# A change to a kernel

A Trainium2 kernel in Tile for eight cores. Each change is traced through the code before it is run; then its result is given, and at the end why.

## The inputs

From the reference program:

~~~python
kernel_name = 'mk_macaron_d1_jaxref_r8_89667c'
~~~

The reference program's inputs, by name, type and shape, before any split over the cores:

~~~text
L0_attn_hidden_states: bfloat16 [2, 2048, 256]
L0_attn_residual: bfloat16 [2, 256, 256]
L0_attn_W_in: bfloat16 [256, 1344]
L0_attn_conv_w: bfloat16 [768, 4]
L0_attn_conv_b: bfloat16 [768]
L0_attn_A_log: bfloat16 [64]
L0_attn_D: bfloat16 [64]
L0_attn_dt_bias: bfloat16 [64]
L0_attn_norm_w: bfloat16 [512]
L0_attn_W_out: bfloat16 [512, 256]
L0_attn_mup_vector: bfloat16 [1344]
L0_ffn_w1: bfloat16 [704, 256]
L0_ffn_w2: bfloat16 [704, 256]
L0_ffn_w3: bfloat16 [256, 704]
~~~

## The kernel

This version passes the check below.

~~~python
import numpy as np
import ml_dtypes
import concourse.tile as tile
import concourse.bass as bass
from concourse import mybir
ACT = mybir.ActivationFunctionType
OP = mybir.AluOpType
BF = mybir.dt.bfloat16
F32 = mybir.dt.float32
AX = mybir.AxisListType
NT = 4
HT = [128] * 5 + [64]
LN_EPS = 1e-5
def input_shard_spec():
    return {}
def _consts():
    r = np.arange(128)
    R, M = r[:, None], r[None, :]
    blkR, blkM = R // 32, M // 32
    cols = []
    ident = (R == M)
    cols += [ident, -1.0 * ident]
    cols.append(M == (R % 8) * 16 + R // 8)
    for i in (1, 2, 3):
        cols.append((R > M) & (R < 32 * i))
    cols.append(R > M)
    cols.append((blkR == blkM) & (R <= M))
    cols.append(R <= M)
    cols.append(np.ones((128, 128)))
    cols.append(blkR < blkM)
    cols.append((R % 32) <= np.arange(32)[None, :])
    for t in range(32):
        cols.append((blkR == blkM) & (R > M) & (R % 32 <= t))
    return np.concatenate([np.asarray(c, np.float32) for c in cols], axis=1).astype(ml_dtypes.bfloat16)
def kernel(tc, ins, outs):
    nc = tc.nc
    g = {k.replace("L0_attn_", "").replace("L0_ffn_", ""): v for k, v in ins.items()}
    out = outs[0]
    cn = _consts()
    NCC = cn.shape[1]
    cdram = nc.inline_tensor(cn, name="kconst")
    msk = np.zeros((8, 4), np.float32)
    for c in range(8):
        for i in (1, 2, 3):
            msk[c, i - 1] = 1.0 if (c % 4) >= i else 0.0
    zdram = nc.inline_tensor(np.zeros((1, 8192), ml_dtypes.bfloat16), name="kzero")
    mdram = nc.inline_tensor(msk, name="kmask")
    x_flat = g["hidden_states"][:, :, :].rearrange("b t d -> (b t) d")
    from contextlib import ExitStack
    es = ExitStack()
    with es:
        sb = es.enter_context(tc.sbuf_pool(name="sb", bufs=1))
        wk = es.enter_context(tc.sbuf_pool(name="wk", bufs=2))
        pff = es.enter_context(tc.psum_pool(name="pff", bufs=3))
        ptp = es.enter_context(tc.psum_pool(name="ptp", bufs=2))
        pmm = es.enter_context(tc.psum_pool(name="pmm", bufs=3))
        def FF(shape):
            return pff.tile(shape, F32, name="ff")
        def TP(shape):
            return ptp.tile(shape, F32, name="tp")
        def MM(shape):
            return pmm.tile(shape, F32, name="mm")
        nc.scalar.preload_act_table_set("silu_and_others")
        pid = nc.gpsimd.partition_id()
        warm = sb.tile([128, 512], BF, name="warm")
        nc.vector.memset(warm[:], 0.0)
        pwarm = FF([128, 512])
        for i in range(15):
            nc.tensor.matmul(pwarm[:], warm[:, 0:128], warm[:], start=True, stop=True)
        w1 = sb.tile([128, 6, 256], BF, name="w1")
        w2 = sb.tile([128, 6, 256], BF, name="w2")
        w3 = sb.tile([128, 2, 704], BF, name="w3")
        for w in (w1, w2):
            nc.gpsimd.memset(w[64:128, 5, :], 0.0)
        xt = sb.tile([128, NT, 256], BF, name="xt")
        xh = sb.tile([3, 256], BF, name="xh")
        cst = sb.tile([128, NCC], BF, name="cst")
        NC0 = 1440
        dma = nc.sync.dma_start
        dma(out=w1[:, 0:5, :], in_=g["w1"][0:640, :].rearrange("(i p) d -> p i d", p=128))
        dma(out=w1[0:64, 5, :], in_=g["w1"][640:704, :])
        nc.scalar.dma_start(out=w2[:, 0:5, :], in_=g["w2"][0:640, :].rearrange("(i p) d -> p i d", p=128))
        nc.scalar.dma_start(out=w2[0:64, 5, :], in_=g["w2"][640:704, :])
        dma(out=cst[:, 0:384], in_=cdram[:, 0:384])
        nc.gpsimd.dma_start(out=xt[:], in_=x_flat[bass.ds(pid * 512, 512), :].rearrange("(j p) d -> p j d", p=128))
        dma(out=w3[:], in_=g["w3"][:, :].rearrange("(k p) h -> p k h", p=128))
        nc.gpsimd.dma_start(out=xh[:], in_=x_flat[bass.ds((pid * 512 + 4093) % 4096, 3), :])
        m4 = sb.tile([128, 4], F32, name="m4")
        nc.gpsimd.dma_start(out=m4[:], in_=mdram[bass.ds(pid, 1), :].to_broadcast([128, 4]))
        wi = sb.tile([128, 2, 1344], BF, name="wi")
        cb = sb.tile([128, 46], BF, name="cb")
        dma(out=cb[:, 10:34], in_=g["conv_w"][:, :].rearrange("(i p) k -> p i k", p=128))
        dma(out=wi[:], in_=g["W_in"][:, :].rearrange("(k p) c -> p k c", p=128))
        dma(out=cb[:, 0:10], in_=g["mup_vector"][0:1280].rearrange("(i p) -> p i", p=128))
        dma(out=cb[:, 34:36], in_=g["conv_b"][512:768].rearrange("(i p) -> p i", p=128))
        dma(out=cb[:, 36:40], in_=g["norm_w"][:].rearrange("(i p) -> p i", p=128))
        dma(out=cb[0:64, 40:41], in_=g["mup_vector"][1280:1344].unsqueeze(1))
        dma(out=cb[0:64, 41:42], in_=g["dt_bias"][:].unsqueeze(1))
        dma(out=cb[0:64, 42:43], in_=g["A_log"][:].unsqueeze(1))
        rows = sb.tile([1, 512], BF, name="rows")
        dma(out=rows[:], in_=g["conv_b"][0:512].unsqueeze(0))
        dma(out=cst[:, 384:NC0], in_=cdram[:, 384:NC0])
        dvec = sb.tile([128, 64], BF, name="dvec")
        dma(out=dvec[:], in_=g["D"][:].unsqueeze(0).to_broadcast([128, 64]))
        wo = sb.tile([128, 4, 256], BF, name="wo")
        wosrc = g["W_out"][:, :].rearrange("(h4 hg q) d -> q hg h4 d", h4=4, q=8)
        for q in range(8):
            dma(out=wo[16 * q:16 * q + 16, :, :], in_=wosrc[q])
        dma(out=cst[:, NC0:], in_=cdram[:, NC0:])
        def C(i, n=1):
            return cst[:, 128 * i:128 * (i + n)]
        ident, nident, PM = C(0), C(1), C(2)
        MX, ME, MB, MT, ONES, MOFF = [C(3), C(4), C(5)], C(6), C(7), C(8), C(9), C(10)
        TRI = cst[:, 1408:1440]
        MD = [cst[:, 1440 + 128 * t:1568 + 128 * t] for t in range(32)]
        ones32 = sb.tile([128, 128], F32, name="ones32")
        nc.vector.memset(ones32[:], 1.0)
        accs = sb.tile([128, 5], F32, name="accs")
        nc.vector.memset(accs[:], 0.0)
        mhalf = sb.tile([128, 4], F32, name="mhalf")
        nc.vector.memset(mhalf[:], -0.5)
        def keep_busy(rhs, n):
            pk = MM([128, 512])
            for _ in range(n):
                nc.tensor.matmul(pk[:, 0:rhs.shape[-1]], ident, rhs, start=True, stop=True)
        def lnorm(src, n, dst):
            st = wk.tile([128, 6], F32, name="lnst", bufs=5)
            mv = wk.tile([128, 2], F32, name="lnmv", bufs=5)
            rs = wk.tile([128, 1], F32, name="lnrs", bufs=5)
            nc.vector.bn_stats(st[0:n, :], src)
            nc.vector.bn_aggr(mv[0:n, :], st[0:n, :])
            nc.vector.tensor_scalar(rs[0:n, :], mv[0:n, 1:2], LN_EPS, None, OP.add)
            with tc.high_priority():
                nc.gpsimd.tensor_tensor(rs[0:n, :], rs[0:n, :], mhalf[0:n, 0:1], OP.pow)
            nc.vector.tensor_scalar(dst, src, mv[0:n, 0:1], rs[0:n, :], OP.subtract, OP.mult)
        def c4(ap):
            return ap.rearrange("p (h4 q hg) -> p h4 q hg", h4=4, q=8)
        def n4(ap):
            return ap.rearrange("p (h4 hg q) -> p h4 q hg", h4=4, q=8)
        def lnT(j, src, dstT, off, P):
            xn = wk.tile([128, 256], BF, name="xn", bufs=4)
            lnorm(src, 128, xn[:])
            pt = P([128, 2, 128])
            for k in range(2):
                nc.tensor.matmul(pt[:, k, :], xn[:, 128 * k:128 * k + 128], ident, start=True, stop=True)
            nc.scalar.copy(dstT[:, :, off + 128 * j:off + 128 * j + 128], pt[:])
        thr = sb.tile([128, 3, 2], F32, name="thr")
        qq = sb.tile([128, 6, 1536], BF, name="qq", tag="big")
        qa = [qq[:, i, :] for i in range(3)]
        qb = [qq[:, 3 + i, :] for i in range(3)]
        w1f = w1[:].rearrange("p a b -> p (a b)")
        w2f = w2[:].rearrange("p a b -> p (a b)")
        w3f = w3[:].rearrange("p a b -> p (a b)")
        def thresholds(i, acc):
            gp = MM([128, 1])
            for n, a in enumerate(acc):
                nc.tensor.matmul(gp[:], ones32[:], accs[:, a:a + 1], start=(n == 0), stop=(n == len(acc) - 1))
            sc = 0.5 / (704.0 * 256.0)
            nc.vector.tensor_scalar(thr[:, i, 0:1], gp[:], sc, 0.5e-8, OP.mult, OP.add)
            nc.vector.tensor_scalar(thr[:, i, 1:2], gp[:], -sc, -0.5e-8, OP.mult, OP.add)
        def quant(i, flat, n):
            a, b = qa[i], qb[i]
            nc.vector.tensor_scalar(a[:, 0:n], flat, thr[:, i, 0:1], None, OP.is_gt)
            nc.vector.tensor_scalar(b[:, 0:n], flat, thr[:, i, 1:2], None, OP.is_lt)
            return a, b
        w1T = sb.tile([128, 2, 704], BF, name="w1T")
        w2T = sb.tile([128, 2, 704], BF, name="w2T")
        w3T = sb.tile([128, 6, 256], BF, name="w3T")
        xnT = sb.tile([128, 2, 515], BF, name="xnT")
        def t12(a, b, dst):
            a3 = a.rearrange("p (i d) -> p i d", d=256)
            b3 = b.rearrange("p (i d) -> p i d", d=256)
            for k in range(2):
                pts = [FF([128, 512]), FF([128, 512])]
                for i in range(6):
                    o = pts[i // 4][:, 128 * (i % 4):128 * (i % 4) + HT[i]]
                    n = HT[i]
                    nc.tensor.matmul(o, a3[0:n, i, 128 * k:128 * k + 128], ident[0:n, 0:n], start=True, stop=False)
                    nc.tensor.matmul(o, b3[0:n, i, 128 * k:128 * k + 128], nident[0:n, 0:n], start=False, stop=True)
                nc.scalar.copy(dst[:, k, 0:512], pts[0][:])
                nc.scalar.copy(dst[:, k, 512:704], pts[1][:, 0:192])
        st0 = sb.tile([128, NT, 6], F32, name="st0")
        mv0 = sb.tile([128, NT, 2], F32, name="mv0")
        rs0 = sb.tile([128, NT], F32, name="rs0")
        junk = wk.tile([128, 1536], BF, name="junk", bufs=1)
        def xn1(j):
            xn = wk.tile([128, 256], BF, name="xn", bufs=4)
            nc.vector.tensor_scalar(xn[:], xt[:, j, :], mv0[:, j, 0:1], rs0[:, j:j + 1], OP.subtract, OP.mult)
            pt = TP([128, 2, 128])
            for k in range(2):
                nc.tensor.matmul(pt[:, k, :], xn[:, 128 * k:128 * k + 128], ident, start=True, stop=True)
            nc.scalar.copy(xnT[:, :, 3 + 128 * j:131 + 128 * j], pt[:])
        with tc.manual_schedule(engines={mybir.EngineType.DVE, mybir.EngineType.Activation, mybir.EngineType.Pool}):
            nc.scalar.activation(junk[:, 0:768], w1f[:, 0:768], ACT.Abs, accum_out=accs[:, 0:1])
            nc.vector.tensor_reduce(accs[:, 1:2], w1f[:, 768:1536], AX.X, OP.add, apply_absolute_value=True)
            nc.scalar.activation(junk[:, 0:768], w2f[:, 0:768], ACT.Abs, accum_out=accs[:, 2:3])
            nc.vector.tensor_reduce(accs[:, 3:4], w2f[:, 768:1536], AX.X, OP.add, apply_absolute_value=True)
            nc.scalar.activation(junk[:, 0:1408], w3f, ACT.Abs, accum_out=accs[:, 4:5])
            thresholds(0, [0, 1])
            keep_busy(xt[:, 0, :], 10)
            a, b = quant(0, w1f, 1536)
            t12(a, b, w1T)
            for j in range(NT):
                nc.vector.bn_stats(st0[:, j, :], xt[:, j, :])
            for j in range(NT):
                nc.vector.bn_aggr(mv0[:, j, :], st0[:, j, :])
            nc.vector.tensor_scalar(rs0[:], mv0[:, :, 1], LN_EPS, None, OP.add)
            nc.gpsimd.tensor_tensor(rs0[:], rs0[:], mhalf[:], OP.pow)
            thresholds(1, [2, 3])
            a, b = quant(1, w2f, 1536)
            xn1(0)
            xn1(1)
            t12(a, b, w2T)
            thresholds(2, [4])
            a, b = quant(2, w3f, 1408)
            xn1(2)
            xn1(3)
            xnh = wk.tile([3, 256], BF, name="xnh", bufs=1)
            lnorm(xh[:], 3, xnh[:])
            pt = TP([128, 2, 128])
            for k in range(2):
                nc.tensor.matmul(pt[:, k, 0:3], xnh[:, 128 * k:128 * k + 128], ident[0:3, 0:3], start=True, stop=True)
            nc.scalar.copy(xnT[:, :, 0:3], pt[:, :, 0:3])
            colh = sb.tile([64, 3], F32, name="colh")
            nc.gpsimd.tensor_copy(colh[:], cb[0:64, 40:43])
            ebase = sb.tile([64, 1], F32, name="ebase")
            nc.gpsimd.memset(ebase[:], float(np.e))
            expa = sb.tile([64, 1], F32, name="expa")
            nc.gpsimd.tensor_tensor(expa[:], ebase[:], colh[:, 2:3], OP.pow)
            wz = sb.tile([128, 2, 512], BF, name="wz")
            for k in range(2):
                nc.gpsimd.tensor_copy(c4(wz[:, k, :]), n4(wi[:, k, 0:512]))
            cbr = sb.tile([128, 512], BF, name="cbr")
            nc.vector.memset(cbr[:], 0.0)
            nc.gpsimd.tensor_copy(c4(cbr[0:1, :]), n4(rows[:]))
        def ffn(xT, off, hg, hf, mid=None):
            cs = 256 * hf
            for i in range(6):
                if mid and i == 2:
                    mid()
                n = HT[i]
                pb = FF([128, 2, 256])
                for q, wT in ((0, w1T), (1, w2T)):
                    for k in range(2):
                        nc.tensor.matmul(pb[0:n, q, :], wT[:, k, 128 * i:128 * i + n],
                                         xT[:, k, off + cs:off + cs + 256], start=(k == 0), stop=(k == 1))
                th = wk.tile([128, 256], BF, name="th", bufs=4)
                nc.scalar.activation(th[0:n, :], pb[0:n, 0, :], ACT.Tanh, scale=0.5)
                nc.vector.scalar_tensor_tensor(hg[0:n, i, cs:cs + 256], th[0:n, :], 1.0, pb[0:n, 1, :], OP.add, OP.mult)
        def down(hg, cs, m):
            po = MM([128, 256])
            for i in range(6):
                n = HT[i]
                nc.tensor.matmul(po[0:m, :], hg[0:n, i, cs:cs + m], w3T[0:n, i, :], start=(i == 0), stop=(i == 5))
            return po
        def w3_transposes():
            a3 = a[:, 0:1408].rearrange("p (k h) -> p k h", k=2)
            b3 = b[:, 0:1408].rearrange("p (k h) -> p k h", k=2)
            for i2 in range(3):
                pt = MM([128, 2, 256])
                for ii in range(2):
                    i = 2 * i2 + ii
                    n = HT[i]
                    for k in range(2):
                        o = pt[0:n, ii, 128 * k:128 * k + 128]
                        nc.tensor.matmul(o, a3[:, k, 128 * i:128 * i + n], ident, start=True, stop=False)
                        nc.tensor.matmul(o, b3[:, k, 128 * i:128 * i + n], nident, start=False, stop=True)
                if i2 < 2:
                    nc.scalar.copy(w3T[:, 2 * i2:2 * i2 + 2, :], pt[:])
                else:
                    nc.scalar.copy(w3T[:, 4, :], pt[:, 0, :])
                    nc.scalar.copy(w3T[0:64, 5, :], pt[0:64, 1, :])
        hg = sb.tile([128, 6, 515], BF, name="hg")
        x1 = sb.tile([128, NT, 256], F32, name="x1")
        x2T = sb.tile([128, 2, 515], BF, name="x2T")
        def down1(j):
            po = down(hg, 128 * j, 128)
            nc.vector.scalar_tensor_tensor(x1[:, j, :], po[:], 0.25, xt[:, j, :], OP.mult, OP.add)
            lnT(j, x1[:, j, :], x2T, 3, TP)
        ffn(xnT, 3, hg, 0, w3_transposes)
        down1(0)
        down1(1)
        phh = MM([128, 2, 6, 3])
        for q, wT in ((0, w1T), (1, w2T)):
            for i in range(6):
                n = HT[i]
                for k in range(2):
                    nc.tensor.matmul(phh[0:n, q, i, :], wT[:, k, 128 * i:128 * i + n], xnT[:, k, 0:3],
                                     start=(k == 0), stop=(k == 1))
        thh = wk.tile([128, 6, 3], BF, name="thh", bufs=1)
        for p0, p1, i0, i1 in ((0, 128, 0, 5), (0, 64, 5, 6)):
            nc.scalar.activation(thh[p0:p1, i0:i1, :], phh[p0:p1, 0, i0:i1, :], ACT.Tanh, scale=0.5)
            nc.vector.scalar_tensor_tensor(hg[p0:p1, i0:i1, 512:515], thh[p0:p1, i0:i1, :], 1.0, phh[p0:p1, 1, i0:i1, :], OP.add, OP.mult)
        poh = down(hg, 512, 3)
        x1h = wk.tile([3, 256], F32, name="x1h", bufs=1)
        nc.vector.scalar_tensor_tensor(x1h[:], poh[0:3, :], 0.25, xh[:], OP.mult, OP.add)
        xnh2 = wk.tile([3, 256], BF, name="xnh2", bufs=1)
        lnorm(x1h[:], 3, xnh2[:])
        nc.vector.tensor_scalar(xnh2[:], xnh2[:], m4[0:3, 0:1], None, OP.mult)
        pt = TP([128, 2, 128])
        for k in range(2):
            nc.tensor.matmul(pt[:, k, 0:3], xnh2[:, 128 * k:128 * k + 128], ident[0:3, 0:3], start=True, stop=True)
        nc.scalar.copy(x2T[:, :, 0:3], pt[:, :, 0:3])
        ffn(xnT, 3, hg, 1)
        cols = sb.tile([128, 40], F32, name="cols")
        nc.vector.tensor_scalar(cols[:], hg[:, 0, 0:40], 0.0, None, OP.mult)
        nc.vector.tensor_tensor(cols[:], cols[:], cb[:, 0:40], OP.add)
        pcol = MM([128, 8])
        nc.tensor.matmul(pcol[:, 0:4], PM, cb[:, 0:4], start=True, stop=True)
        nc.tensor.matmul(pcol[:, 4:8], PM, cb[:, 36:40], start=True, stop=True)
        colp = sb.tile([128, 8], F32, name="colp")
        nc.vector.tensor_copy(colp[:], pcol[:])
        diag = sb.tile([128, 6, 4, 128], BF, name="diag")
        for i in (4, 5, 0, 1, 2, 3):
            for t in range(4):
                nc.scalar.activation(diag[:, i, t, :], PM if i < 4 else ident, ACT.Copy, scale=cols[:, 10 + 4 * i + t:11 + 4 * i + t])
        xc = sb.tile([128, NT, 4, 512], BF, name="xc", tag="xc")
        dma(out=xc[:].rearrange("p a b c -> p (a b c)"), in_=zdram[:, :].to_broadcast([128, NT * 2048]))
        ev = sb.tile([128, 11, 576], BF, name="ev")
        dma(out=ev[:, 0:3, :].rearrange("p a b -> p (a b)"), in_=zdram[:, 0:1728].to_broadcast([128, 1728]))
        raw = sb.tile([128, 6, 515], BF, name="raw")
        sz = sb.tile([128, 4, 512], BF, name="sz")
        xs = sb.tile([128, NT, 512], BF, name="xs")
        bs = sb.tile([128, 2, 512], BF, name="bs")
        dtu = sb.tile([64, 512], F32, name="dtu")
        def rawh():
            pth = MM([128, 6, 3])
            for i in range(6):
                for k in range(2):
                    nc.tensor.matmul(pth[:, i, :], wi[:, k, 512 + 128 * i:640 + 128 * i], x2T[:, k, 0:3], start=(k == 0), stop=(k == 1))
            nc.vector.tensor_tensor(raw[:, :, 0:3], pth[:], cols[:, 4:10].unsqueeze(2).to_broadcast([128, 6, 3]), OP.mult)
        def proj_raw(hf):
            cs = 3 + 256 * hf
            for pr in (2, 0, 1):
                pc = FF([128, 2, 256])
                for ii in range(2):
                    i = 2 * pr + ii
                    for k in range(2):
                        nc.tensor.matmul(pc[:, ii, :], wi[:, k, 512 + 128 * i:640 + 128 * i], x2T[:, k, cs:cs + 256], start=(k == 0), stop=(k == 1))
                    nc.vector.tensor_scalar(raw[:, i, cs:cs + 256], pc[:, ii, :], cols[:, 4 + i:5 + i], None, OP.mult)
        def proj_dt():
            pdt = TP([64, 512])
            for k in range(2):
                nc.tensor.matmul(pdt[:], wi[:, k, 1280:1344], x2T[:, k, 3:515], start=(k == 0), stop=(k == 1))
            nc.scalar.activation(dtu[:], pdt[:], ACT.Softplus, scale=colh[:, 0:1], bias=colh[:, 1:2])
        def proj_z(hf):
            cs, ds = 3 + 256 * hf, slice(256 * hf, 256 * hf + 256)
            for pr in range(2):
                pc = FF([128, 2, 256])
                for ii in range(2):
                    h4 = 2 * pr + ii
                    for k in range(2):
                        nc.tensor.matmul(pc[:, ii, :], wz[:, k, 128 * h4:128 * h4 + 128], x2T[:, k, cs:cs + 256], start=(k == 0), stop=(k == 1))
                    nc.scalar.activation(sz[:, h4, ds], pc[:, ii, :], ACT.Silu, scale=colp[:, h4:h4 + 1])
        def conv_bc(hf):
            ds = slice(256 * hf, 256 * hf + 256)
            pc = MM([128, 2, 256])
            for i in range(2):
                for t in range(4):
                    nc.tensor.matmul(pc[:, i, :], diag[:, 4 + i, t, :], raw[:, 4 + i, 256 * hf + t:256 * hf + t + 256], start=(t == 0), stop=(t == 3))
                nc.scalar.activation(bs[:, i, ds], pc[:, i, :], ACT.Silu, bias=cols[:, 34 + i:35 + i])
        def conv_x(j):
            pc = MM([128, 4, 128])
            nc.tensor.matmul(pc[:].rearrange("p a b -> p (a b)"), ONES, cbr[:], start=True, stop=False, skip_group_check=True)
            for h4 in range(4):
                for t in range(4):
                    nc.tensor.matmul(pc[:, h4, :], raw[:, h4, 128 * j + t:128 * j + t + 128], diag[:, h4, t, :],
                                     start=False, stop=(h4 == 3 and t == 3), skip_group_check=True)
            nc.scalar.activation(xs[:, j, :], pc[:].rearrange("p a b -> p (a b)"), ACT.Silu)
        def dt_path():
            nc.vector.tensor_scalar(dta[:, 0, :], dtu[:], expa[:], -1.0, OP.mult, OP.mult)
            nc.vector.tensor_copy(dta[:, 1, :], dtu[:])
            pta = TP([128, 2, NT, 64])
            for v in range(2):
                for j in range(NT):
                    nc.tensor.matmul(pta[:, v, j, :], dta[:, v, 128 * j:128 * j + 128], ident[0:64, 0:64], start=True, stop=True)
            nc.vector.tensor_copy(adt[:], pta[:])
        def bT():
            pbt = TP([128, NT, 128])
            for j in range(NT):
                nc.tensor.matmul(pbt[:, j, :], bs[:, 0, 128 * j:128 * j + 128], ident, start=True, stop=True)
            return pbt[:]
        won = sb.tile([128, 4, 256], BF, name="won")
        bt = sb.tile([128, NT, 128], BF, name="bt")
        dta = sb.tile([64, 2, 512], BF, name="dta")
        adt = sb.tile([128, 2, NT, 64], BF, name="adt")
        ab, dtb = adt[:, 0], adt[:, 1]
        E = sb.tile([128, 8, NT, 64], BF, name="E")
        msg = sb.tile([128, 576], BF, name="msg")
        abf = ab.rearrange("p j h -> p (j h)")
        msets = (None, ME, MX[0], MX[1], MX[2], MB, ONES, MT)
        EEND, EE, EX, EB, EDEC, ET = 0, 1, (2, 3, 4), 5, 6, 7
        def decay_sets(half):
            pe = FF([128, 2, NT, 64])
            for s in range(2):
                m = msets[2 * half + s]
                if m is None:
                    o = pe[:, s, :, :].rearrange("p j h -> p (j h)")
                    nc.tensor.matmul(o, ME, abf, start=True, stop=False, skip_group_check=True)
                    for n in (1, 2, 3):
                        nc.tensor.matmul(o[:, 0:256 - 64 * n], ONES, abf[:, 64 * n:256], start=False, stop=(n == 3), skip_group_check=True)
                else:
                    nc.tensor.matmul(pe[:, s, :, :].rearrange("p j h -> p (j h)"), m, abf, start=True, stop=True)
            nc.scalar.activation(E[:, 2 * half:2 * half + 2, :, :], pe[:], ACT.Exp)
        def bc(ap64):
            return ap64.rearrange("p (h4 hg) -> p h4 hg", h4=4).unsqueeze(2).to_broadcast([128, 4, 8, 16])
        def sc(e, j):
            return bc(E[:, e, j, :])
        down1(2)
        down1(3)
        for h4 in range(4):
            nc.scalar.activation(won[:, h4, :], wo[:, h4, :], ACT.Copy, scale=colp[:, 4 + h4:5 + h4])
        with tc.manual_schedule(engines={mybir.EngineType.Activation}):
            proj_raw(0)
            rawh()
            keep_busy(x2T[:, 0, 3:259], 12)
            proj_dt()
            dt_path()
            conv_bc(0)
            conv_x(0)
            conv_x(1)
            proj_raw(1)
            proj_z(0)
            conv_bc(1)
            conv_x(2)
            conv_x(3)
            proj_z(1)
            nc.vector.tensor_copy(bt[:], bT())
            decay_sets(0)
            ptot = TP([128, 64])
            for j in range(NT):
                nc.tensor.matmul(ptot[:], ONES, ab[:, j, :], start=(j == 0), stop=(j == NT - 1))
            nc.scalar.copy(msg[:, 512:576], ptot[:])
            decay_sets(1)
            decay_sets(2)
        dtx = sb.tile([128, NT, 512], BF, name="dtx")
        T = sb.tile([128, NT, 512], BF, name="T")
        G = sb.tile([128, NT, 64, 32], BF, name="G", tag="big")
        cbd = [sb.tile([128, 32], BF, name=f"cbd{j}") for j in range(NT)]
        cbo = [sb.tile([128, 128], BF, name=f"cbo{j}") for j in range(NT)]
        dxs = [sb.tile([128, 512], BF, name=f"dx{j}") for j in range(NT)]
        y2s = [sb.tile([128, 512], BF, name=f"y2_{j}") for j in range(NT)]
        yds = [sb.tile([128, 512], BF, name=f"yd{j}") for j in range(NT)]
        x2 = sb.tile([128, NT, 256], F32, name="x2")
        x3T = sb.tile([128, 2, 515], BF, name="x3T")
        po, ptile, xes, pw, mv3, rs3, rst = ({} for _ in range(7))
        def f_dtx(j):
            nc.vector.tensor_tensor(c4(dtx[:, j, :]), c4(xs[:, j, :]), bc(dtb[:, j, :]), OP.mult)
            for c in range(4):
                dma(out=xc[32 * c:32 * c + 32, j, c, :], in_=dtx[32 * c:32 * c + 32, j, :])
            nc.gpsimd.tensor_tensor(c4(dxs[j][:]), c4(xs[:, j, :]), bc(dvec[:]), OP.mult)
        def f_cb(j):
            ts = slice(128 * j, 128 * j + 128)
            pcb = TP([128, 160])
            for c in range(4):
                cs = slice(128 * j + 32 * c, 128 * j + 32 * c + 32)
                nc.tensor.matmul(pcb[32 * c:32 * c + 32, 0:32], bs[:, 0, cs], bs[:, 1, cs], start=True, stop=True, tile_position=(0, 32 * c))
            nc.tensor.matmul(pcb[:, 32:160], bs[:, 0, ts], bs[:, 1, ts], start=True, stop=True)
            nc.vector.tensor_tensor(cbd[j][:], pcb[:, 0:32], TRI, OP.mult)
            nc.vector.tensor_tensor(cbo[j][:], pcb[:, 32:160], MOFF, OP.mult)
        def f_msg():
            pm = MM([128, 512])
            for j in range(NT):
                xm = wk.tile([128, 512], BF, name="si", bufs=4)
                nc.vector.tensor_tensor(c4(xm[:]), c4(dtx[:, j, :]), sc(EEND, j), OP.mult)
                nc.tensor.matmul(pm[:], bt[:, j, :], xm[:], start=(j == 0), stop=(j == NT - 1))
            return pm
        def f_xe(j):
            xes[j] = wk.tile([128, 512], BF, name="xe", bufs=3)
            nc.vector.tensor_tensor(c4(xes[j][:]), c4(dtx[:, j, :]), sc(EE, j), OP.mult)
        def f_T(j):
            ps = MM([128, 512])
            nc.tensor.matmul(ps[:], bt[:, j, :], xes[j][:], start=True, stop=False)
            td = wk.tile([128, 512], BF, name="td")
            nc.vector.tensor_tensor(c4(td[:]), c4(T[:, j, :]), sc(EDEC, j), OP.mult)
            nc.tensor.matmul(ps[:], ident, td[:], start=False, stop=True)
            nc.scalar.copy(T[:, j + 1, :], ps[:])
        def gexp(hf, q0, q1):
            for q in range(q0, q1):
                pd = FF([128, 4, 128])
                for t in range(4):
                    nc.tensor.matmul(pd[:, t, :], MD[4 * q + t], abf[:, 128 * hf:128 * hf + 128], start=True, stop=True)
                nc.scalar.activation(G[:, 2 * hf:2 * hf + 2, :, 4 * q:4 * q + 4].rearrange("p j h t -> p t (j h)"), pd[:], ACT.Exp)
        def f_xi(j):
            xis = [dtx[:, j, :]]
            for i in (1, 2, 3):
                xi = wk.tile([128, 512], BF, name="xi", bufs=9)
                (nc.gpsimd if j >= 2 else nc.vector).tensor_tensor(c4(xi[:]), c4(dtx[:, j, :]), sc(EX[i - 1], j), OP.mult)
                xis.append(xi[:])
            po[j] = MM([128, 512])
            for i in (3, 2, 1, 0):
                nc.tensor.matmul(po[j][32 * i:32 * i + 32, :], cbo[j][:, 32 * i:32 * i + 32], xis[i], start=True, stop=True, tile_position=(0, 32 * i))
        def f_y2(j):
            src = po[j][:]
            if j == 3:
                nc.scalar.copy(y2s[j][:], src)
                src = y2s[j][:]
            nc.vector.tensor_tensor(c4(y2s[j][:]), c4(src), sc(EB, j), OP.mult)
        def f_G(j):
            (nc.gpsimd if j == 3 else nc.vector).tensor_tensor(G[:, j], G[:, j], cbd[j][:].unsqueeze(1).to_broadcast([128, 64, 32]), OP.mult)
            py = MM([128, 4, 8, 16])
            for hgi in range(16):
                for h4 in range(4):
                    rhs = xc[:, j, :, 128 * h4:128 * h4 + 128].rearrange("p c (q g) -> p c q g", g=16)[:, :, :, hgi]
                    nc.tensor.matmul(py[32 * h4:32 * h4 + 32, :, :, hgi], G[:, j, 16 * h4 + hgi, :], rhs,
                                     start=True, stop=True, tile_position=(0, 32 * h4))
            nc.scalar.copy(yds[j][:], py[:].rearrange("p a b c -> p (a b c)"))
        pv = nc.vector.partition_id()
        wv = sb.tile([128, 3, 64], F32, name="wv")
        wvb = sb.tile([128, 3, 64], BF, name="wvb")
        A = lambda i: ev[:, bass.ds(pv + (3 - i), 1), 512:576].rearrange("p a f -> p (a f)")
        nc.vector.memset(wv[:, 0, :], 0.0)
        def f_wv():
            nc.vector.tensor_copy(wv[:, 1, :], A(1))
            nc.vector.tensor_tensor(wv[:, 2, :], wv[:, 1, :], A(2), OP.add)
            nc.scalar.activation(wv[:], wv[:], ACT.Exp)
        def f_sin():
            for i in range(3):
                nc.vector.tensor_scalar(wvb[:, i, :], wv[:, i, :], m4[:, i:i + 1], None, OP.mult)
            psi = TP([128, 512])
            for i in (1, 2, 3):
                si = wk.tile([128, 512], BF, name="si", bufs=4)
                nc.vector.tensor_tensor(c4(si[:]), c4(ev[:, bass.ds(pv + (3 - i), 1), 0:512].rearrange("p a f -> p (a f)")), bc(wvb[:, i - 1, :]), OP.mult)
                nc.tensor.matmul(psi[:], ident, si[:], start=(i == 1), stop=(i == 3))
            nc.scalar.copy(T[:, 0, :], psi[:])
        pcs, y3s = {}, {}
        def f_sd(j):
            ts = slice(128 * j, 128 * j + 128)
            pcs[j] = MM([128, 512])
            nc.tensor.matmul(pcs[j][:], bs[:, 1, ts], T[:, j, :], start=True, stop=True)
        def f_y3(j):
            y3 = wk.tile([128, 512], BF, name="y3", bufs=3)
            y3s[j] = y3
            nc.vector.tensor_tensor(c4(y3[:]), c4(pcs[j][:]), sc(ET, j), OP.mult)
            ptile[j] = FF([128, 4, 128])
            first = True
            for src in (dxs[j], y2s[j], y3):
                for h4 in range(4):
                    nc.tensor.matmul(ptile[j][:, h4, :], src[:, 128 * h4:128 * h4 + 128], ident, start=first, stop=False, skip_group_check=True)
                    first = False
            for c in range(4):
                nc.tensor.matmul(ptile[j][:, :, 32 * c:32 * c + 32], yds[j][:, 128 * c:128 * c + 128], ident.rearrange("p (h t) -> p h t", h=4),
                                 start=False, stop=(c == 3), skip_group_check=True)
        def f_gT(j):
            ts = slice(128 * j, 128 * j + 128)
            gT = wk.tile([128, 4, 128], BF, name="gT")
            nc.vector.tensor_tensor(gT[:], ptile[j][:], sz[:, :, ts], OP.mult)
            sq = wk.tile([128, 4, 128], BF, name="sq")
            nc.scalar.activation(sq[:], gT[:], ACT.Square)
            pw[j] = TP([128, 512])
            for i in range(6):
                nc.tensor.matmul(pw[j][:, 384:512], ident, y3s[j][:, 0:128], start=True, stop=True, skip_group_check=True)
            for h4 in range(4):
                nc.tensor.matmul(pw[j][:, 0:256], gT[:, h4, :], won[:, h4, :], start=(h4 == 0), stop=(h4 == 3))
            for h4 in range(4):
                nc.tensor.matmul(pw[j][:, 256:257], sq[:, h4, :], cst[:, 128 * 9:128 * 9 + 1], start=(h4 == 0), stop=(h4 == 3))
        def f_rst(j):
            rst[j] = wk.tile([128, 2], F32, name="rst", bufs=4)
            nc.vector.tensor_scalar(rst[j][:, 0:1], pw[j][:, 256:257], 1.0 / 512.0, LN_EPS, OP.mult, OP.add)
            nc.gpsimd.tensor_tensor(rst[j][:, 1:2], rst[j][:, 0:1], mhalf[:, 0:1], OP.pow)
        def f_x2(j):
            nc.vector.scalar_tensor_tensor(x2[:, j, :], pw[j][:, 0:256], rst[j][:, 1:2], x1[:, j, :], OP.mult, OP.add)
            st = wk.tile([128, 6], F32, name="lnst", bufs=5)
            mv3[j] = wk.tile([128, 2], F32, name="lnmv", bufs=5)
            rs3[j] = wk.tile([128, 2], F32, name="rs3", bufs=4)
            nc.vector.bn_stats(st[:], x2[:, j, :])
            nc.vector.bn_aggr(mv3[j][:], st[:])
            nc.vector.tensor_scalar(rs3[j][:, 0:1], mv3[j][:, 1:2], LN_EPS, None, OP.add)
            nc.gpsimd.tensor_tensor(rs3[j][:, 0:1], rs3[j][:, 0:1], mhalf[:, 0:1], OP.pow)
        def f_xn(j):
            nc.vector.scalar_tensor_tensor(rs3[j][:, 1:2], mv3[j][:, 0:1], -1.0, rs3[j][:, 0:1], OP.mult, OP.mult)
            xn = wk.tile([128, 256], BF, name="xn", bufs=4)
            nc.scalar.activation(xn[:], x2[:, j, :], ACT.Identity, scale=rs3[j][:, 0:1], bias=rs3[j][:, 1:2])
            pt = MM([128, 2, 128])
            for k in range(2):
                nc.tensor.matmul(pt[:, k, :], xn[:, 128 * k:128 * k + 128], ident, start=True, stop=True)
            nc.scalar.copy(x3T[:, :, 128 * j:128 * j + 128], pt[:])
        with tc.manual_schedule(engines={mybir.EngineType.DVE, mybir.EngineType.Pool, mybir.EngineType.Activation}):
            for j in range(NT):
                f_dtx(j)
                f_cb(j)
            keep_busy(xs[:, 3, :], 8)
            pm = f_msg()
            f_xe(0)
            nc.vector.tensor_copy(msg[:, 0:512], pm[:])
            with tc.collective(replica_groups=[list(range(8))], shared_outs=[ev[:]], sems=1) as cc:
                (recv,) = cc.sems
                cc.remote_dma_broadcast_einops(ev[:, 3:11, :], msg[:], remote_sem=recv, repeat="R p f -> S p R f")
                cc.wait_inc(recv, 16, acquire=[ev[:]])
            gexp(0, 0, 8)
            f_xe(1)
            f_xe(2)
            f_xi(0)
            f_xi(1)
            f_xi(2)
            decay_sets(3)
            gexp(1, 0, 3)
            f_G(0)
            f_wv()
            f_y2(0)
            gexp(1, 3, 6)
            f_G(1)
            f_sin()
            f_sd(0)
            f_y2(1)
            gexp(1, 6, 8)
            f_T(0)
            f_y2(2)
            f_xi(3)
            f_y3(0)
            f_sd(1)
            f_y2(3)
            f_gT(0)
            f_T(1)
            f_y3(1)
            f_G(2)
            f_sd(2)
            f_gT(1)
            f_T(2)
            f_rst(0)
            f_x2(0)
            f_y3(2)
            f_rst(1)
            f_G(3)
            f_sd(3)
            f_gT(2)
            f_xn(0)
            f_x2(1)
            f_y3(3)
            f_rst(2)
            f_xn(1)
            f_gT(3)
            f_x2(2)
            f_rst(3)
            f_xn(2)
            f_x2(3)
            f_xn(3)
        hg2 = sb.tile([128, 6, 515], BF, name="hg")
        oview = out[:, :, :].rearrange("b t d -> (b t) d").rearrange("(r j p) d -> j p r d", r=8, j=NT)
        fin = sb.tile([128, NT, 256], BF, name="fin")
        eos = sb.tile([128, NT, 8, 256], BF, name="eos", tag="xc")
        def ffn2(c0, n):
            for i in range(6):
                m = HT[i]
                pb = FF([128, 2, 256])
                for q, wT in ((0, w1T), (1, w2T)):
                    for k in range(2):
                        nc.tensor.matmul(pb[0:m, q, 0:n], wT[:, k, 128 * i:128 * i + m], x3T[:, k, c0:c0 + n], start=(k == 0), stop=(k == 1))
                th = wk.tile([128, 256], BF, name="th", bufs=4)
                nc.scalar.activation(th[0:m, 0:n], pb[0:m, 0, 0:n], ACT.Tanh, scale=0.5)
                nc.vector.scalar_tensor_tensor(hg2[0:m, i, c0:c0 + n], th[0:m, 0:n], 1.0, pb[0:m, 1, 0:n], OP.add, OP.mult)
        with tc.collective(replica_groups=[list(range(8))], shared_outs=[eos[:]], sems=4) as cc:
            def down2(j):
                po = down(hg2, 128 * j, 128)
                nc.vector.scalar_tensor_tensor(fin[:, j, :], po[:], 0.25, x2[:, j, :], OP.mult, OP.add)
                eo = eos[:, j]
                cc.remote_dma_broadcast_einops(eo, fin[:, j, :], remote_sem=cc.sems[j], repeat="R p f -> S p R f")
            def store(j):
                cc.wait_inc(cc.sems[j], 16, acquire=[eos[:, j]])
                nc.sync.dma_start(out=oview[j], in_=eos[:, j])
            ffn2(0, 256)
            down2(0)
            down2(1)
            ffn2(256, 128)
            ffn2(384, 128)
            store(0)
            down2(2)
            store(1)
            down2(3)
            store(2)
            store(3)
~~~

## The check

Each version is built for the chip and then run in the instruction-level simulator with its race detector on. The run must end, and the outputs must be finite and agree with the reference within bounds. A version can fail by a data race, a semaphore race, a deadlock, NaN or inf, wrong values, a read of memory that it has not written, or a refusal by the build. The simulator fills memory that was never written with NaN and refuses most reads of bytes that still belong to an earlier tile. Tile gives a tile its slot at its first write; tiles of one tag take their slots in the order in which the code first writes them, while other ready work may be reordered; a deadlock over slots is found when the kernel is built. The race detector takes semaphore waits and drains, with what follows from them, as order. Queue order serves between TensorE's matmuls and transposes, except in the row-tile case below; on another engine it does not order a compute instruction's write after an earlier compute instruction's read, whatever the distance. It also counts as data races, when nothing orders them, two engines on one PSUM bank and 32-partition quadrant, reads included; two matmuls from different row tiles of one tiling mode into one bank and quadrant; and two Pool instructions in which different Q7 cores both read or both write the same 16 partitions, the cores being counted from each operand's start partition. A wait on an engine's compute instruction covers its earlier compute instructions. Most reads of SBUF or PSUM bytes last written under another tensor's name are refused, padding included.

## Change 1, to the kernel above

~~~diff
--- before.py
+++ after.py
@@ -498,6 +498,7 @@
             nc.vector.tensor_tensor(c4(y2s[j][:]), c4(src), sc(EB, j), OP.mult)
         def f_G(j):
             (nc.gpsimd if j == 3 else nc.vector).tensor_tensor(G[:, j], G[:, j], cbd[j][:].unsqueeze(1).to_broadcast([128, 64, 32]), OP.mult)
+        def f_Gy(j):
             py = MM([128, 4, 8, 16])
             for hgi in range(16):
                 for h4 in range(4):
@@ -596,10 +597,12 @@
             decay_sets(3)
             gexp(1, 0, 3)
             f_G(0)
+            f_Gy(0)
             f_wv()
             f_y2(0)
             gexp(1, 3, 6)
             f_G(1)
+            f_Gy(1)
             f_sin()
             f_sd(0)
             f_y2(1)
@@ -609,24 +612,26 @@
             f_xi(3)
             f_y3(0)
             f_sd(1)
-            f_y2(3)
-            f_gT(0)
+            f_G(2)
+            f_G(3)
             f_T(1)
             f_y3(1)
-            f_G(2)
+            f_gT(0)
             f_sd(2)
+            f_y2(3)
+            f_T(2)
             f_gT(1)
-            f_T(2)
             f_rst(0)
+            f_Gy(2)
+            f_y3(2)
+            f_sd(3)
             f_x2(0)
-            f_y3(2)
             f_rst(1)
-            f_G(3)
-            f_sd(3)
+            f_y3(3)
             f_gT(2)
+            f_x2(1)
+            f_Gy(3)
             f_xn(0)
-            f_x2(1)
-            f_y3(3)
             f_rst(2)
             f_xn(1)
             f_gT(3)
~~~

### Trace

1. The hunks in order.
 - Hunk 1 splits `f_G(j)`. The multiply into `G[:, j]` stays in `f_G`; the `py` MM tile, its 64 matmuls and the ACT copy into `yds[j]` become `f_Gy(j)`.
 - Hunk 2 calls `f_Gy(0)` right after `f_G(0)` and `f_Gy(1)` right after `f_G(1)`.
 - Hunk 3 moves `f_G(2)` and `f_G(3)` earlier, `f_y2(3)` and `f_gT(0)` later, and `f_T(2)` before `f_gT(1)`. It places `f_Gy(2)`, `f_y3(2)`, `f_sd(3)`, `f_y3(3)`, `f_gT(2)`, `f_x2(1)` and `f_Gy(3)` in a new order. Tags touched are mm (3 slots), ff (3) and tp (2). No shapes or semaphores change.

2. Does the split leave any name dangling? `f_Gy` uses `G`, `xc`, `yds`, `MM` and its argument `j`, all from the enclosing scope; `py` is local. For j=0 and j=1 the two calls are adjacent, so the issued sequence equals the old one.

3. Are the moved multiplies fed? `f_G(2)` and `f_G(3)` read `G[:, 2]` and `G[:, 3]`, filled by `gexp(1, 0, 3)`, `gexp(1, 3, 6)` and `gexp(1, 6, 8)`: q = 0..7, hence all 32 columns. The last of these calls still precedes `f_xi(3)`. `cbd[2]` and `cbd[3]` come from `f_cb`. The Pool multiply for j=3 works on SBUF only, so the PSUM ban on GpSimd is not met.

4. Do the mm slots cycle? At `f_xi(2)`, po0, po1 and po2 hold all three. py0 waits for `f_y2(0)`, a DVE read behind `f_wv`'s two DVE operations; neither of those needs the ACT exponential queued behind py0's copy. So po0 frees, py0 runs, and its copy frees the slot again.
 - In the middle, po3 and pcs1 are live and `f_T(1)` takes the third slot, freed by its ACT copy. `f_y3(1)` frees pcs1, `f_sd(2)` takes pcs2, and `f_y2(3)` frees po3 through its ACT copy.
 - Later, `f_T(2)` and py2 each use a slot and release it by an ACT copy. `f_y3(2)` frees pcs2, `f_sd(3)` takes pcs3, and `f_y3(3)`'s DVE multiply frees that. Never more than three are needed.

5. Do ff and tp cycle? ptile0 and ptile1 are both live before `f_gT(0)`, two of three; ptile2 follows `f_gT(1)`, and ptile3 joins it before `f_gT(2)`. pw0 and pw1 fill tp. `f_gT(2)` needs pw0, whose last read is in `f_x2(0)`, listed earlier; `f_gT(3)` needs pw1, read last in `f_x2(1)`, also earlier. No cycle arises.

6. Are the inputs of the state path ready? `f_sd(2)` reads `T[:, 2, :]` from `f_T(1)`, and `f_sd(3)` reads `T[:, 3, :]` from `f_T(2)`; both precede. `f_y3(3)` reads `y2s[3]`, written by `f_y2(3)` well before, and `dxs[3]` from `f_dtx(3)`.

7. Who writes `yds[j]` before each `f_y3(j)`? The reader is `nc.tensor.matmul(ptile[j][:, :, 32 * c:32 * c + 32], yds[j][:, 128 * c:128 * c + 128], ...)`. The only writer is `nc.scalar.copy(yds[j][:], py[:]...)` in `f_Gy(j)`.
 - j=0: `f_Gy(0)` comes before `f_y3(0)`.
 - j=1: `f_Gy(1)` comes before `f_y3(1)`.
 - j=2: `f_Gy(2)` stands directly before `f_y3(2)`.
 - j=3: the list reads `f_rst(1)`, `f_y3(3)`, `f_gT(2)`, `f_x2(1)`, `f_Gy(3)`. The reader comes first.

8. Could scheduling repair that order? Dependencies are traced in program order, so the four matmuls with c=0..3 find no earlier writer of `yds[3]`; the later copy becomes a write after a read. That keeps the copy behind the matmuls rather than ahead of them. `yds[3]` is a fresh tile from `sb.tile([128, 512], BF, name=f"yd{j}")`, with its own tag and no memset, so its bytes hold nothing under that name. Before the change, `f_G(3)` contained the copy and stood ahead of `f_y3(3)`.

9. What does the read yield? Unwritten bytes in the stationary operand would feed ptile3, then `f_gT(3)`, pw3, `x2[:, 3, :]` and `out`. The read itself is the first fault. NaN downstream would come second. The read even precedes the tile's slot assignment; how the builder reports that is not in the printed lines.

10. Forecast: slots, semaphores and the other moves hold, but `f_y3(3)` reads `yds[3]` before `f_Gy(3)` makes its only write, on every schedule. The run is expected to fail as a read of memory never written. A build complaint or deadlock over the unplaced tile, or NaN, is the lesser possibility.

Verdict before the run: it reads memory that it has not written, or goes out of bounds (chance of passing: 3 in 100).

### Result

The version read memory that it had not written, or went out of bounds.

~~~text
concourse.bass_interp.WorkerFailure: Worker process crashed during simulation: 1 (exit code 1), 2 (exit code 1), 3 (exit code 1), 4 (exit code 1), 5 (exit code 1), 6 (exit code 1), 7 (exit code 1), 8 (exit code 1)
Worker 1 raised RuntimeError: Attempt to read data for sbuf tensor yd3_933 (id: 120) accessed memory that's uninitialized
(The other workers' errors are in this exception's `raised`, and on stderr.)
~~~

## Trying a fix

Step 7 found it: the message's `yd3_933` is `yds[3]`, whose sole writer runs in `f_Gy(3)`, behind the reader `f_y3(3)`. Calls 0 to 2 are ordered correctly. Moving the reader behind the writer keeps the split and the late `f_Gy(3)`.

~~~diff
--- before.py
+++ after.py
@@ -628,8 +628,8 @@
             f_x2(0)
             f_rst(1)
-            f_y3(3)
             f_gT(2)
             f_x2(1)
             f_Gy(3)
+            f_y3(3)
             f_xn(0)
             f_rst(2)
~~~

The copy into `yds[3]` now precedes its four readers, and `f_gT(3)` still follows `f_y3(3)`. `pcs[3]` stays live across `f_Gy(3)`, so mm holds two of three tiles there. ptile3 takes a slot after `f_gT(2)`, and `y3` reuses the slot released by `f_gT(0)`. pw2 and pw3 still follow `f_x2(0)` and `f_x2(1)`. A second fault among the other moves is the remaining risk, and a small one. Chance of passing: 92 in 100.

The patched version passed the check.

The passing run confirms that `f_y3(3)` behind `f_Gy(3)` cures the read, and that the other moves build and run together, though none was tested alone; the patched version was not run on a chip. The patch gives up one placement of the change: the multiply into `y3` and all of ptile3's matmuls are now listed after `f_gT(2)` and `f_x2(1)`. Leaving `f_y3(3)` where the change put it and moving `f_Gy(3)` up in front of it would also put the write first; that was not run.

## Why change 1 failed

Most reads of a tile need a write to it that stands earlier in the code; that a version can fail by a read of memory that it has not written comes from the stated check, the need for the earlier place from step 8, and the missing write from the code. In the passing kernel the copy was part of `f_G(3)`, which stood before `f_y3(3)`; the change put it into `f_Gy(3)`, listed after `f_y3(3)`.

On a chip (not run) the code alone shows the harm: those matmuls would add whatever bytes lie in `yd3` into `ptile[3]`, hence into `x2[:, 3, :]` and `out`.

The trace in hindsight. The forecast was right. Step 7 decided it by listing writer against reader for each j, and step 8 ruled out rescue by scheduling.

Step 1's list of tags is too short: the moved helpers also write tiles of `wk` tags, such as `y3` with three slots and `gT`, `sq` and `td` with two each. Nothing failed by it: the build of the patched version found no deadlock over slots.

Step 9 left open how the builder treats a read before the tile's first write; the result settles that the build went through and the simulator reported it. The trace named no second fault, and the run of the patched version showed none.

To carry over. When a helper is split and its halves are called at separate places, check for each index that the half holding a buffer's only write is still listed before every helper that reads the buffer.
